# A change to a kernel

A Trainium2 kernel in raw Bass. Each change is traced through the code before it is run; then its result is given, and at the end why.

## The inputs

From the reference program:

~~~python
kernel_name = 'mk_conv_preact_d4_conv_nchw1024_r4_d56de8'
~~~

The reference program's inputs, by name, type and shape:

~~~text
x: float32 [8, 256, 16, 16]
L0_conv_conv_w: float32 [256, 281]
L0_conv_conv_b: float32 [256]
L1_conv_w_qkv: float32 [24, 8]
L1_conv_b_qkv: float32 [24]
L2_conv_W: float32 [256, 256]
L2_conv_gamma: float32 [1]
L3_conv_gate_w: float32 [8, 256]
L3_conv_w1: float32 [8, 256, 256]
L3_conv_w2: float32 [8, 256, 256]
L3_conv_w3: float32 [8, 256, 256]
~~~

## The kernel

This version passes the check below. Parts that the changes do not touch are left out, as marked.

~~~python
import concourse.bass as bass
from concourse import mybir
from contextlib import ExitStack
def conv_stack_kernel(nc, x, conv_wT, conv_cT, conv_b, qkv_blocks, qk_bias, v_bias, gram_wT, gamma,
                      gate_wT, w13T, w2T, identity, ones, group_ones, edge_mask, expert_rank,
                      before, tables,
                      out):
    fp32, bf16 = mybir.dt.float32, mybir.dt.bfloat16
    ALU, ACT, AX = mybir.AluOpType, mybir.ActivationFunctionType, mybir.AxisListType.X
    AXY = mybir.AxisListType.XY
    B, C, SIDE = x.shape[0], x.shape[1], x.shape[2]
    N = SIDE * SIDE
    P = 128
    H = C // P
    T = B * N
    TILES = T // P
    CH = 512
    NCH = T // CH
    BPC = CH // N
    GROUP = 8
    K = 5
    NK = K * K
    REACH = (K // 2) * (SIDE + 1)
    WIN = 2 * REACH + 1
    ROW = P + 2 * REACH
    HEADS, D = 32, C // 32
    PARTS = 3
    KR = PARTS * PARTS * D
    HPG = 4
    NG = HEADS // HPG
    UPG = HPG * 4
    UNITS = NG * UPG
    UW = B * P
    ER = 8
    LAG = 5
    RS = 4
    SLOT = 3
    BQ = B // 2
    E = gate_wT.shape[1]
    TOP = 2
    PAIRS = TOP * TILES
    SLOTS = (TOP * T + E * (P - 1)) // P
    YROWS = T + P
    YR = 4
    EPS = 1e-5
    ROUND = 1.5 * 2.0 ** 23
    EPS_NORM2 = 1e-24
    gram_dram = nc.dram_tensor("gram_rows", (TILES, P, ROW), fp32, kind="Internal").ap()
    part_dram = nc.dram_tensor("qk_parts", (2, PARTS, C, T), bf16, kind="Internal").ap()
    row_dram = nc.dram_tensor("token_rows", (YROWS, C + E), fp32, kind="Internal").ap()
    y_dram = nc.dram_tensor("pair_rows", (TOP * T + SLOTS * P, C), fp32, kind="Internal").ap()
    ctx = ExitStack()
    with ctx:
        def sb(name, shape, dt=fp32):
            return ctx.enter_context(nc.sbuf_tensor(name, shape, dt))
        def sem(name):
            return ctx.enter_context(nc.semaphore(name))
        def view(t, off, dims, rows=P):
            width = 1
            for s in t.shape[1:]:
                width *= s
            return bass.AP(t, off, [[width, rows]] + [list(d) for d in dims])
        x_res = sb("x_res", [P, H, T])
        x_hat = sb("x_hat", [P, H, T])
        work = sb("work", [P, H * T])
        e_ring = sb("e_ring", [P, ER, UW])
        scratch = sb("scratch", [P, 6144])
        q_stack = sb("q_stack", [KR, HPG, T], bf16)
        k_stack = sb("k_stack", [KR, HPG, T], bf16)
        v_slot = sb("v_slot", [P, B * H, HPG, HPG * D])
        w13_sb = sb("w13_sb", [P, H, E * 2 * C])
        w2_sb = sb("w2_sb", [P, H, E * C])
# ... lines 73 to 95 left out
        slot_e = sb("slot_e", [P, SLOTS + 1], mybir.dt.int32)
        SPC = H * BPC
        stats = sb("stats", [P, NCH, SPC, 6])
        gn = sb("gn", [P, NCH, 4, SPC])
        gn_tmp = sb("gn_tmp", [P, SPC])
        m_bf = sb("m_bf", [P, 2, P], bf16)
        ps = ctx.enter_context(nc.psum_tensor("ps", [P, 8, CH], fp32))
        TPC = CH // P
        rnorm = scratch[:, 0:CH]
        GST = CH
        BAND = GST + 2 * TPC * ROW
        COR = BAND + TILES * WIN
        YB = COR + TILES * NK
        cor_t = view(e_ring, 0, [[1, T]], rows=NK)
        o_sb = scratch[:, 0:CH]
        parts = scratch[:, :].bitcast(bf16).rearrange("p (s a t) -> p s a t", s=2, a=PARTS)
        s_sum = x_hat[:, 0, 0:2 * P].rearrange("p (s n) -> p s n", s=2)
        s_ln = x_hat[:, 0, 2 * P:4 * P].rearrange("p (s n) -> p s n", s=2)
        s_inv = x_hat[:, 0, CH:CH + RS * P].rearrange("p (s n) -> p s n", s=RS)
        rest = e_ring[:, 2:4, :].rearrange("p a (s c) -> p (a s) c", s=2)
        xt = e_ring[:, 0, :].rearrange("p (s n c) -> p s n c", s=2, n=2)
        xxt = e_ring[:, 1, :].rearrange("p (s n c) -> p s n c", s=2, n=2)
        cx = e_ring[:, 2, :].rearrange("p (s n c) -> p s n c", s=2, n=2)
        rows = work[:, :].rearrange("p (t c) -> p t c", t=TILES)
        SEC = PAIRS * SLOTS
        hot_lo = e_ring[:, 0:2, :].rearrange("p a b -> p (a b)").bitcast(bf16).rearrange("p (j n) -> p j n", j=PAIRS)
        hot_hi = e_ring[:, 2:4, :].rearrange("p a b -> p (a b)").bitcast(bf16)[:, 0:3 * SEC].rearrange(
            "p (s j k) -> p s j k", s=3, j=PAIRS)
        XR = 8
        x_rows = view(e_ring, 5 * UW, [[C + E, XR], [1, C + E]])
        x_turned = view(e_ring, 4 * UW, [[C, 2], [1, C]])
        gelu1 = view(e_ring, 4 * UW + 2 * C, [[C, 2], [1, C]])
        gated = view(scratch, 4096, [[C, 2], [1, C]])
        gated_t = view(scratch, 4096 + 2 * C, [[C, 2], [1, C]])
        y_rows = view(scratch, 4096 + 4 * C, [[C, 4], [1, C]])
        y_back = [buf.rearrange("p (t c) -> p t c", t=TILES) for buf in (work[:, :], x_hat[:, :].rearrange("p h t -> p (h t)"))]
        COL = 11 * TILES * E
        POS, HI, LO = (COL + 128 + i * PAIRS for i in range(3))
        START = COL + 128 + 3 * PAIRS
        TILE_N = START + 4 * E
        OWN = TILE_N + E
        EXPERT = OWN + SLOTS * E
        EMPTY = EXPERT + SLOTS
        GATE = EMPTY + SLOTS
        OWN_GATE = GATE + SLOTS
        AWAY = OWN_GATE + E
        RANK = 32
        HUGE = 3.0e38
        v_all = work[:, :].rearrange("p (t c) -> p t c", t=TILES)
        GN_BANK = (5, 5, 7, 7)
        CONV_BANK = ((6, 7), (1, 4))
        def bank(i):
            return ps[:, i, :]
        def s_view(off, *dims):
            return view(scratch, off, dims)
        x_in = [sem(f"x_in{c}") for c in range(NCH)]
        first_in, conv_in, consts_in, w_in = sem("first_in"), sem("conv_in"), sem("consts_in"), sem("w_in")
        pool_init = sem("pool_init")
        gn_sums = [sem(f"gn_sums{k}") for k in range(4)]
        gn_group, gn_var, gn_rstd, gn_coef = (sem("gn_" + n) for n in ("group", "var", "rstd", "coef"))
        xhat_act, xhat_dve = sem("xhat_act"), sem("xhat_dve")
        dve_chain, act_chain = sem("dve_chain"), sem("act_chain")
        sq_done, n2_done, n2_floor, rn_done, fn_done = (sem(n) for n in ("sq_done", "n2_done", "n2_floor", "rn_done", "fn_done"))
        gram_done, gram_row = sem("gram_done"), sem("gram_row")
        gram_out = [sem(f"gram_out{c}") for c in range(NCH)]
        band_in = [sem(f"band_in{c}") for c in range(NCH)]
        parts_out = [sem(f"parts_out{n}") for n in range(4 * H)]
        cor_done, cor_tr, cor_t_done, y_done, relu_done, x1_done = (
            sem(n) for n in ("cor_done", "cor_tr", "cor_t_done", "y_done", "relu_done", "x1_done"))
        qk_done, part1, rest_done, part2, part3 = (
            sem(n) for n in ("qk_done", "part1", "rest_done", "part2", "part3"))
        v_done, v_stored = sem("v_done"), sem("v_stored")
        stack_in = [sem(f"stack_in{i}") for i in range(HPG)]
        scores_done, max_done, sub_done, exp_done, sum_done, ln_done = (
            sem(n) for n in ("scores_done", "max_done", "sub_done", "exp_done", "sum_done", "ln_done"))
        r_done, norm_done, pv_done = (sem(n) for n in ("r_done", "norm_done", "pv_done"))
        v_slot_ready = [sem(f"v_slot_ready{i}") for i in range(HPG)]
        acc_out, acc_tr, x2_added = (sem(n) for n in ("acc_out", "acc_tr", "x2_added"))
        tr2_done, xt_done, cx_done, cx_out, xx_done, xx_out, o_done, x3_done, xsum_done = (
            sem(n) for n in ("tr2_done", "xt_done", "cx_done", "cx_out", "xx_done", "xx_out", "o_done", "x3_done",
                             "xsum_done"))
        logits_done, logits_read, shifted, gate_exp, comb_done, gate_own, gate_done = (
# ... lines 178 to 191 left out
        def slot_steps(eng, step):
            inside = lambda k: not isinstance(k, int) or 0 <= k < SLOTS
            for s in range(7):
                step(s, s, inside)
            with eng.Fori(0, (SLOTS - 7) // XR) as i:
                for r in range(7, 7 + XR):
                    step(i * XR + r, r % XR, inside)
            for s in range(SLOTS, SLOTS + 3):
                step(s, s % XR, inside)
        def attention_steps(eng, step):
            for u in range(UPG):
                step(u, u, u, 0, lambda k: k <= u)
            with eng.Fori(0, (NG - 2) // SLOT) as t:
                for j in range(1, SLOT + 1):
                    for u in range(UPG):
                        step(t * (SLOT * UPG) + (j * UPG + u), j * UPG + u, u, t * SLOT + j, lambda k: True)
            for u in range(UPG):
                step((NG - 1) * UPG + u, (NG - 1) * UPG + u, u, NG - 1, lambda k: True)
            for u in range(LAG):
                step(UNITS + u, UNITS + u, u, NG, lambda k: k > u)
        def score_banks(v):
            return ps[:, 2 * (v % SLOT):2 * (v % SLOT) + 2, :]
        def later_than(U, k):
            return not isinstance(U, int) or U >= k
        assert (SLOTS - 7) % XR == 0 and (NG - 2) % SLOT == 0 and UPG % ER == 0
        block = ctx.enter_context(nc.Block())
        FIRST, CONV, LATER = 3, 4, 9
        @block.sync
        def _(sp):
            for c in range(NCH):
                for h in range(H):
                    sp.dma_start(x_res[:, h, c * CH:(c + 1) * CH].rearrange("p (b n) -> p b n", b=BPC),
                                 x[c * BPC:(c + 1) * BPC, h * P:(h + 1) * P].rearrange("b p y x -> p b (y x)")
                                 ).then_inc(x_in[c], 16)
                if c == 0:
                    for dst, src in ((conv_wT_sb[:], conv_wT.rearrange("h p o -> p h o")), (mask_sb[:], edge_mask),
                                     (conv_cT_sb[:], conv_cT), (conv_b_sb[:], conv_b)):
                        sp.dma_start(dst, src).then_inc(conv_in, 16)
            later = ((qkv_sb[:], qkv_blocks.rearrange("s p o -> p s o")), (qk_bias_sb[:], qk_bias), (v_bias_sb[:], v_bias),
                     (gram_wT_sb[:], gram_wT.rearrange("h p o -> p h o")), (gamma_sb[:], gamma),
                     (gate_sb[:], gate_wT.rearrange("(h p) e -> p h e", p=P)), (rank_sb[:], expert_rank),
                     (before_sb[:], before), (tab[:], tables))
            for dst, src in later:
                sp.dma_start(dst, src).then_inc(consts_in, 16)
            sp.wait_ge(pool_init, 2)
            zeros = v_slot[:, :].rearrange("p a h d -> p (a h d)")
            sp.dma_start(row_dram[T:YROWS], zeros[:, 0:C + E]).then_inc(zero_out, 16)
            for c in range(NCH):
                sp.wait_ge(gram_row, TPC * (c + 1))
                sp.dma_start(gram_dram[c * TPC:(c + 1) * TPC].rearrange("t p r -> p t r"),
                             view(scratch, GST + (c % 2) * TPC * ROW, [[ROW, TPC], [1, ROW]])
                             ).then_inc(gram_out[c], 16)
                sp.wait_ge(gram_out[c], 16)
                skew = bass.AP(gram_dram.tensor, c * TPC * P * ROW, [[ROW + 1, P], [P * ROW, TPC], [1, WIN]])
                sp.dma_start(view(scratch, BAND + c * TPC * WIN, [[WIN, TPC], [1, WIN]]), skew
                             ).then_inc(band_in[c], 16)
            def load_stack(g, i):
                row = (g * HPG + i) * D * T
                for a in range(PARTS):
                    rows_a = slice(a * PARTS * D, (a + 1) * PARTS * D)
                    q_src = bass.AP(part_dram.tensor, row, [[C * T, PARTS], [T, D], [1, T]])
                    k_src = bass.AP(part_dram.tensor, row + (PARTS + a) * C * T, [[0, PARTS], [T, D], [1, T]])
                    sp.dma_start(q_stack[rows_a, i, :], q_src).then_inc(stack_in[i], 16)
                    sp.dma_start(k_stack[rows_a, i, :], k_src).then_inc(stack_in[i], 16)
            for n in range(4 * H):
                sp.wait_ge(part3, NCH // 2 * (n + 1))
                h, s, cols = n // 4, n // 2 % 2, slice(n % 2 * (T // 2), (n % 2 + 1) * (T // 2))
                dst = bass.AP(part_dram.tensor, (s * PARTS * C + h * P) * T + n % 2 * (T // 2), [[T, P], [C * T, PARTS], [1, T // 2]])
                sp.dma_start(dst, parts[:, s, :, cols]).then_inc(parts_out[n], 16)
                if n == 3:
                    for i in range(4):
                        sp.wait_ge(parts_out[i], 16)
                    for i in range(HPG):
                        load_stack(0, i)
            for n in range(4, 8):
                sp.wait_ge(parts_out[n], 16)
            for i in range(HPG):
                sp.wait_ge(scores_done, 4 * (i + 1))
                load_stack(1, i)
            with sp.Fori(1, NG - 1) as g:
                for i in range(HPG):
                    sp.wait_ge(scores_done, g * UPG + 4 * (i + 1))
                    load_stack(g + 1, i)
            for c in range(NCH):
                sp.wait_ge(row_done, BPC * (c + 1))
                sp.dma_start(row_dram[c * CH:(c + 1) * CH, 0:C].rearrange("(t p) c -> p t c", p=P),
                             rows[:, c * TPC:(c + 1) * TPC]).then_inc(row_out, 16)
            sp.wait_ge(comb_done, 1)
            sp.dma_start(row_dram[0:T, C:C + E].rearrange("(t p) e -> p t e", p=P),
                         s_view(7 * TILES * E, [E, TILES], [1, E])).then_inc(row_out, 16)
            for i in range(YR):
                sp.wait_ge(y_out[i], 16 * ((SLOTS - i + YR - 1) // YR))
            for b in range(B):
                for k in range(TOP):
                    sp.dma_start(y_back[k][:, H * b:H * (b + 1)],
                                 y_dram[k * T + b * N:k * T + (b + 1) * N].rearrange("(t p) c -> p t c", p=P)
                                 ).then_inc(y_in[b], 16)
            for b in range(B):
                sp.wait_ge(x4_done, b + 1)
                sp.dma_start(out[b].rearrange("(h p) y x -> p h (y x)", p=P),
                             x_res[:, :, b * N:(b + 1) * N]).then_inc(out_done, 16)
            sp.wait_ge(out_done, 16 * B)
        @block.gpsimd
        def _(pool):
            nc.gpsimd.memset(view(scratch, GST, [[1, 2 * TPC * ROW]]), 0.0).then_inc(pool_init, 1)
            nc.gpsimd.memset(v_slot[:], 0.0).then_inc(pool_init, 1)
            pool.wait_ge(pool_init, 2)
            for n in range(2 * H * NCH):
                s, c = n // NCH, n % NCH
                pool.wait_ge(part2, n + 1)
                nc.gpsimd.tensor_tensor(parts[:, s % 2, 2, c * CH:(c + 1) * CH], rest[:, n % 4],
                                        parts[:, s % 2, 1, c * CH:(c + 1) * CH], ALU.subtract).then_inc(part3, 1)
            def weights(U, u):
                pool.wait_ge(r_done, U + 1)
                ev = e_ring[:, u % ER, :]
                nc.gpsimd.tensor_tensor(ev, ev, view(x_hat, CH + (u % RS) * P, [[0, BQ], [1, P], [0, 2]]), ALU.mult
                                        ).then_inc(norm_done, 1)
            with pool.Fori(0, NG) as g:
                for u in range(UPG):
                    weights(g * UPG + u, u)
            for b in range(B):
                pool.wait_ge(xhat_act, B * 2 + b + 1)
                pool.wait_ge(xhat_dve, B * 2 + b + 1)
                nc.gpsimd.tensor_tensor(x_res[:, :, b * N:(b + 1) * N], x_res[:, :, b * N:(b + 1) * N],
                                        x_hat[:, :, b * N:(b + 1) * N], ALU.add).then_inc(xsum_done, 1)
            pool.wait_ge(tiles_hot, 1)
            nc.gpsimd.tensor_tensor(hot_hi[:, 0], hot_hi[:, 2], view(tab, TILE0, [[1, PAIRS], [0, SLOTS]]),
                                    ALU.mult).then_inc(tiles_scaled, 1)
            pool.wait_ge(plan_done, 1)
            pool.wait_ge(row_out, 16 * (NCH + 1))
            pool.wait_ge(zero_out, 16)
            def gather(k):
                if k >= XR:
                    pool.wait_ge(xtr_done, k - XR + 1)
                    pool.wait_ge(gate_done, k - XR + 1)
                nc.gpsimd.indirect_dma_start(out=x_rows[:, k % XR], out_offset=None, in_=row_dram[:, :],
                                             in_offset=bass.IndirectOffsetOnAxis(ap=slot_x[:, k:k + 1], axis=0)
                                             ).then_inc(xr_in[k % XR], 16)
            for k in range(XR):
                gather(k)
            for k in range(SLOTS):
                pool.wait_ge(ye_out, k + 1)
                if k == 0:
                    pool.wait_ge(plan_done, 2)
                nc.gpsimd.indirect_dma_start(out=y_dram[:, :], in_=y_rows[:, k % YR], in_offset=None,
                                             out_offset=bass.IndirectOffsetOnAxis(ap=slot_y[:, k:k + 1], axis=0)
                                             ).then_inc(y_out[k % YR], 16)
                if k + XR < SLOTS:
                    gather(k + XR)
        @block.scalar
        def _(act):
            chain = [0]
            def link(ins):
                chain[0] += 1
                ins.then_inc(act_chain, 1)
                act.wait_ge(act_chain, chain[0])
            for dst, src in ((group_sb[:], group_ones), (ones_sb[:], ones), (ident[:], identity)):
                act.dma_start(dst, src).then_inc(first_in, 16)
            def power(dst, src, done):
                link(nc.scalar.activation(dst, src, ACT.Ln))
                nc.scalar.activation(dst, dst, ACT.Exp, scale=-0.5).then_inc(done, 1)
            def deviation(k, c):
                act.wait_ge(gn_var, NCH * k + c + 1)
                power(gn[:, c, 2], gn[:, c, 1], gn_rstd)
            def normalise(k, c):
                act.wait_ge(gn_coef, NCH * k + c + 1)
                for i in range(BPC):
                    cols = slice((c * BPC + i) * N, (c * BPC + i + 1) * N)
                    nc.scalar.activation(x_hat[:, 0, cols], x_res[:, 0, cols], ACT.Identity,
                                         bias=gn[:, c, 3, i:i + 1], scale=gn[:, c, 2, i:i + 1]).then_inc(xhat_act, 1)
# ... lines 362 to 364 left out
            def squares_of(c):
                act.wait_ge(xhat_act, BPC * (c + 1))
                act.wait_ge(xhat_dve, BPC * (c + 1))
                nc.scalar.activation(view(work, c * CH, [[T, H], [1, CH]]), x_hat[:, :, c * CH:(c + 1) * CH],
                                     ACT.Square).then_inc(sq_done, 1)
            def gram_rows(c):
                for t in range(TPC):
                    i, hb = c * TPC + t, t % 2
                    act.wait_ge(gram_done, i + 1)
                    if i == 0:
                        act.wait_ge(pool_init, 1)
                    if t == 0 and c >= 2:
                        act.wait_ge(gram_out[c - 2], 16)
                    off = GST + (c % 2) * TPC * ROW + t * ROW + (0 if hb else REACH)
                    nc.scalar.activation(view(scratch, off, [[1, ROW - REACH]]), ps[:, 2 + i % 2, 0:ROW - REACH],
                                         ACT.Copy).then_inc(gram_row, 1)
            def turned_correlations(d):
                act.wait_ge(cor_tr, d + 1)
                nc.scalar.activation(cor_t[:, d * CH:(d + 1) * CH], ps[0:NK, 0, :], ACT.Copy).then_inc(cor_t_done, 1)
            def conv_out(d):
                if d == 0:
                    act.wait_ge(conv_in, 16 * CONV)
                for o in range(H):
                    act.wait_ge(y_done, H * d + o + 1)
                    if d >= 1:
                        act.wait_ge(x1_done, d)
                    nc.scalar.activation(view(scratch, YB + o * CH, [[1, CH]]), bank(CONV_BANK[d % 2][o]), ACT.Relu,
                                         bias=conv_b_sb[:, o:o + 1]).then_inc(relu_done, 1)
            deviation(0, 0)
            normalise(0, 0)
            squares_of(0)
            act.wait_ge(x_in[NCH - 1], 16 * H)
            for dst, src in ((w13_sb[:, 0, :], w13T[0]), (w13_sb[:, 1, :], w13T[1]), (w2_sb[:, 0, :], w2T[0]), (w2_sb[:, 1, :], w2T[1])):
                act.dma_start(dst, src).then_inc(w_in, 16)
            for t in range(NCH + 1):
                if t < NCH:
# ... lines 401 to 407 left out
                    squares_of(t + 1)
                if 0 <= t - 1 < NCH:
                    turned_correlations(t - 1)
                if 0 <= t - 2:
                    deviation(1, t - 2)
                    normalise(1, t - 2)
                if 0 <= t - 1 < NCH:
                    conv_out(t - 1)
            act.wait_ge(consts_in, 16 * LATER)
            nc.scalar.activation(before_bf[:], before_sb[:], ACT.Copy).then_inc(act_chain, 1)
            nc.scalar.activation(ones_bf[:], ones_sb[:], ACT.Copy).then_inc(act_chain, 1)
            chain[0] += 2
            def second_part(n):
                s, c = n // NCH, n % NCH
                act.wait_ge(rest_done, n + 1)
                nc.scalar.activation(parts[:, s % 2, 1, c * CH:(c + 1) * CH], rest[:, n % 4], ACT.Copy).then_inc(part2, 1)
            for n in range(2 * H * NCH):
                s, c = n // NCH, n % NCH
                if c % 2 == 0 and s >= 2:
                    act.wait_ge(parts_out[2 * (s - 2) + c // 2], 16)
                act.wait_ge(qk_done, n + 1)
                nc.scalar.activation(parts[:, s % 2, 0, c * CH:(c + 1) * CH], bank(n % 4), ACT.Identity,
                                     bias=qk_bias_sb[:, s % 2:s % 2 + 1]).then_inc(part1, 1)
                if n == 0:
                    deviation(1, NCH - 1)
                    normalise(1, NCH - 1)
                if n >= 1:
                    second_part(n - 1)
            second_part(2 * H * NCH - 1)
            def fill_v(g, i):
                nc.scalar.activation(view(v_slot, i * (HPG * D + D), [[HPG * HPG * D, B * H], [1, D]]),
                                     view(work, g * (HPG * D) + i * D, [[C, B * H], [1, D]]),
                                     ACT.Copy).then_inc(v_slot_ready[i], 1)
            def exponentials(U, v, u):
                act.wait_ge(sub_done, U + 1)
                if later_than(U, ER):
                    act.wait_ge(pv_done, U - ER + 1)
                nc.scalar.activation(e_ring[:, u % ER, :], score_banks(v), ACT.Exp).then_inc(exp_done, 1)
            def logarithm(U, u):
                act.wait_ge(sum_done, U + 1)
                nc.scalar.activation(s_ln[:, u % 2], s_sum[:, u % 2], ACT.Ln).then_inc(ln_done, 1)
            def inverse(U, u):
                act.wait_ge(ln_done, U + 1)
                if later_than(U, RS):
                    act.wait_ge(norm_done, U - RS + 1)
                nc.scalar.activation(s_inv[:, u % RS], s_ln[:, u % 2], ACT.Exp, scale=-1.0).then_inc(r_done, 1)
            def evacuate(g):
                act.wait_ge(pv_done, g * UPG)
                nc.scalar.activation(o_sb, bank(6), ACT.Copy).then_inc(acc_out, 1)
            def attention_step(U, v, u, g, has):
                if has(1):
                    exponentials(U - 1, v - 1, (u - 1) % UPG)
                if has(2):
                    logarithm(U - 2, (u - 2) % UPG)
                    inverse(U - 2, (u - 2) % UPG)
                if u == LAG - 1 and has(LAG):
                    evacuate(g)
                if u in (0, 1, 2, LAG) and has(u + 1) and has(0):
                    i = min(u, HPG - 1)
                    act.wait_ge(pv_done, g * UPG - 4 * (HPG - 1 - i))
                    fill_v(g, i)
            act.wait_ge(v_stored, TILES)
            act.wait_ge(pool_init, 2)
            act.wait_ge(part3, 2 * H * NCH)
            for i in range(HPG):
                fill_v(0, i)
            attention_steps(act, attention_step)
            deviation(2, 0)
            normalise(2, 0)
            def row_copy(j):
                act.wait_ge(rtr_done, j + 1)
                nc.scalar.activation(rows[:, 2 * j:2 * j + 2], ps[:, 5, :].rearrange("p (t c) -> p t c", t=2),
                                     ACT.Copy).then_inc(row_done, 1)
            for b in range(B + 1):
                if b < B:
                    act.wait_ge(tr2_done, b + 1)
                    nc.scalar.activation(xt[:, b % 2], bank(b % 2), ACT.Copy).then_inc(xt_done, 1)
                    act.wait_ge(xx_done, b + 1)
                    if b >= 2:
                        act.wait_ge(o_done, b - 1)
                    nc.scalar.activation(xxt[:, b % 2], bank(2), ACT.Copy).then_inc(xx_out, 1)
                if b + 1 < NCH:
                    deviation(2, b + 1)
# ... lines 491 to 505 left out
            def slot_step(s, r, body):
                if body(s):
                    act.wait_ge(xtr_done, s + 1)
                    if not isinstance(s, int) or s >= 2:
                        act.wait_ge(h_done, s - 1)
                    nc.scalar.activation(x_turned[:, r % 2], ps[:, 2 + r % 2, 0:C], ACT.Copy).then_inc(xt_out, 1)
                if body(s - 1):
                    act.wait_ge(h_done, s)
# ... lines 514 to 516 left out
                if body(s - 2):
                    act.wait_ge(gtr_done, s - 1)
                    if not isinstance(s, int) or s >= 4:
                        act.wait_ge(ye_done, s - 3)
                    nc.scalar.activation(gated_t[:, r % 2], ps[:, 4 + r % 2, 0:C], ACT.Copy).then_inc(gt_done, 1)
            slot_steps(act, slot_step)
        @block.vector
        def _(dve):
            chain = [0]
            def count(ins):
                chain[0] += 1
                ins.then_inc(dve_chain, 1)
            def link(*all_ins):
                for ins in all_ins:
                    count(ins)
                dve.wait_ge(dve_chain, chain[0])
            def statistics(k, c):
                for h in range(H):
                    for i in range(BPC):
                        b = c * BPC + i
                        count(nc.vector.bn_stats(stats[:, c, h * BPC + i], x_res[:, h, b * N:(b + 1) * N]))
                dve.wait_ge(dve_chain, chain[0])
                square, mean, scaled = (view(stats, c * SPC * 6 + i, [[6, SPC], [3, 2]]) for i in range(3))
                link(nc.vector.tensor_tensor(square, mean, mean, ALU.mult))
                nc.vector.scalar_tensor_tensor(out=square, in0=scaled, scalar=2.0 / N, in1=square, op0=ALU.mult,
                                               op1=ALU.add).then_inc(gn_sums[k], 1)
            def variance(k, c):
                dve.wait_ge(gn_group, NCH * k + c + 1)
                pg = view(ps, GN_BANK[k] * CH, [[2, SPC], [1, 2]])
                mean, var = gn[:, c, 0], gn[:, c, 1]
                link(nc.vector.tensor_copy(mean, pg[:, :, 1]))
                link(nc.vector.tensor_tensor(gn_tmp[:], mean, mean, ALU.mult))
                link(nc.vector.tensor_tensor(var, pg[:, :, 0], gn_tmp[:], ALU.subtract))
                nc.vector.tensor_scalar(var, var, 0.0, EPS, ALU.max, ALU.add).then_inc(gn_var, 1)
# ... lines 551 to 563 left out
            def floor_of_norms(c):
                dve.wait_ge(n2_done, c + 1)
                nc.vector.tensor_scalar(rnorm, bank(0), EPS_NORM2, None, ALU.max).then_inc(n2_floor, 1)
            def unit_vectors(c):
                nc_cols = slice(c * CH, (c + 1) * CH)
                dve.wait_ge(rn_done, c + 1)
                nc.vector.tensor_tensor(view(work, c * CH, [[T, H], [1, CH]]), x_hat[:, :, nc_cols],
                                        view(scratch, 0, [[0, H], [1, CH]]), ALU.mult).then_inc(fn_done, 1)
                dve.wait_ge(fn_done, c + 1)
            def correlations(d):
                dve.wait_ge(band_in[d], 16)
                if d == 0:
                    dve.wait_ge(conv_in, 16 * CONV)
                nc.vector.tensor_tensor(view(scratch, COR + d * TPC * NK, [[NK, TPC], [K, K], [1, K]]),
                                        view(scratch, BAND + d * TPC * WIN, [[WIN, TPC], [1, K], [SIDE, K]]),
                                        view(mask_sb, 0, [[0, TPC], [1, K], [0, K]]), ALU.mult).then_inc(cor_done, 1)
            def add_conv(d):
                dve.wait_ge(relu_done, H * (d + 1))
                xr = x_res[:, :, d * CH:(d + 1) * CH]
                nc.vector.tensor_tensor(xr, xr, view(scratch, YB, [[CH, H], [1, CH]]), ALU.add).then_inc(x1_done, 1)
                dve.wait_ge(x1_done, d + 1)
            dve.wait_ge(x_in[0], 16 * H)
# ... lines 586 to 605 left out
                if t + 2 < NCH:
                    dve.wait_ge(x_in[t + 2], 16 * H)
                    statistics(0, t + 2)
                if t + 1 < NCH:
                    second_half(0, t + 1)
                if 0 <= t - 2:
                    variance(1, t - 2)
                    second_half(1, t - 2)
            dve.wait_ge(consts_in, 16 * LATER)
            for n in range(2 * H * NCH):
                s, c = n // NCH, n % NCH
                dve.wait_ge(part1, n + 1)
                if n >= 4:
                    dve.wait_ge(part3, n - 3)
                nc.vector.scalar_tensor_tensor(out=rest[:, n % 4], in0=bank(n % 4), scalar=qk_bias_sb[:, s % 2:s % 2 + 1],
                                               in1=parts[:, s % 2, 0, c * CH:(c + 1) * CH], op0=ALU.add,
                                               op1=ALU.subtract).then_inc(rest_done, 1)
                dve.wait_ge(v_done, n + 1)
                nc.vector.tensor_tensor(v_all[:, n].rearrange("p (r d) -> p r d", d=D),
                                        ps[:, 6 + n % 2, 0:C].rearrange("p (r d) -> p r d", d=D),
                                        view(v_bias_sb, 0, [[0, HEADS], [1, D]]), ALU.add).then_inc(v_stored, 1)
            def by_position(ap):
                return ap.rearrange("p (q n k) -> p n q k", q=BQ, k=2)
            def maximum(U, v, u):
                dve.wait_ge(scores_done, U + 1)
                if later_than(U, 2):
                    dve.wait_ge(sub_done, U - 1)
                nc.vector.tensor_reduce(m_bf[:, u % 2], by_position(score_banks(v).rearrange("p a c -> p (a c)")), AXY, ALU.max
                                        ).then_inc(max_done, 1)
            def total(U, u):
                dve.wait_ge(exp_done, U + 1)
                if later_than(U, 2):
                    dve.wait_ge(ln_done, U - 1)
                nc.vector.tensor_reduce(s_sum[:, u % 2], by_position(e_ring[:, u % ER, :]), AXY, ALU.add).then_inc(sum_done, 1)
            def add_heads(g, group):
                dve.wait_ge(acc_tr, group)
                xr = view(x_res, g * (HPG * D) - HPG * D, [[T, H], [N, B], [1, HPG * D]])
                nc.vector.tensor_tensor(xr, xr, view(ps, 7 * CH, [[N, H], [HPG * D, B], [1, HPG * D]]),
                                        ALU.add).then_inc(x2_added, 1)
            def attention_step(U, v, u, g, has):
                if has(0):
                    maximum(U, v, u)
                if has(1):
                    total(U - 1, (u - 1) % UPG)
                if u == LAG + 2 and has(LAG + 3):
                    add_heads(g, g)
            attention_steps(dve, attention_step)
# ... lines 653 to 660 left out
                def per_token(i):
                    return s_view(i * TILES * E + c * TPC * E, [E, tiles], [1, E])
                def column(i):
                    return s_view(COL + i * TILES + c * TPC, [1, tiles], [0, E])
                def best(logit, top, hot):
                    col, first = (s_view(COL + i * TILES + c * TPC, [1, tiles]) for i in (top, 2))
                    link(nc.vector.tensor_reduce(col, per_token(logit), AX, ALU.max))
                    link(nc.vector.tensor_tensor(per_token(3), per_token(logit), column(top), ALU.is_equal))
                    link(nc.vector.tensor_tensor(per_token(3), per_token(3), view(rank_sb, 0, [[0, tiles], [1, E]]), ALU.mult))
                    link(nc.vector.tensor_reduce(first, per_token(3), AX, ALU.max))
                    link(nc.vector.tensor_tensor(per_token(hot), per_token(3), column(2), ALU.is_equal))
# ... lines 672 to 716 left out
            def col(i):
                return s_view(COL + i * TILES, [1, TILES])
            def per_token(i):
                return s_view(i * TILES * E, [E, TILES], [1, E])
            def column(i):
                return s_view(COL + i * TILES, [1, TILES], [0, E])
            def starts(buf, back, *dims):
                return s_view(START + buf * 2 * E + E - back, *(dims or ([1, E],)))
            nc.vector.tensor_tensor(col(3), col(1), col(0), ALU.subtract).then_inc(shifted, 1)
            count(nc.vector.memset(starts(0, E, [1, 4 * E]), 0.0))
            dve.wait_ge(ranks_done, NCH)
# ... lines 728 to 782 left out
            def slot_step(s, r, body):
                if body(s):
# ... lines 785 to 787 left out
                    nc.vector.tensor_tensor(s_view(OWN_GATE, [1, E]), x_rows[:, r, C:C + E],
                                            view(scratch, s * E + OWN, [[1, E]]), ALU.mult).then_inc(gate_own, 1)
                    dve.wait_ge(gate_own, s + 1)
                    nc.vector.tensor_reduce(view(scratch, s + GATE, [[1, 1]]), s_view(OWN_GATE, [1, E]), AX, ALU.add
# ... lines 792 to 798 left out
                if body(s - 3):
# ... lines 800 to 802 left out
                    nc.vector.tensor_scalar(y_rows[:, (r + 1) % YR], ps[:, 6 + (r + 1) % 2, 0:C],
                                            view(scratch, (s - 3) + GATE, [[1, 1]]), None, ALU.mult).then_inc(ye_out, 1)
            slot_steps(dve, slot_step)
            for i in range(B + 1):
# ... lines 807 to 817 left out
        def _(pe):
            def group_norm(k, c):
                q = NCH * k + c
                pe.wait_ge(gn_sums[k], c + 1)
                if q >= 1:
                    pe.wait_ge(gn_var, q)
                for i in range(2):
                    last = nc.tensor.matmul(view(ps, GN_BANK[k] * CH, [[2, SPC], [1, 2]]), group_sb[:],
                                            stats[:, c, :, 3 * i:3 * i + 2], start=(i == 0), stop=(i == 1))
                last.then_inc(gn_group, 1)
            def normed(k, b):
                pe.wait_ge(xhat_act, B * k + b + 1)
                pe.wait_ge(xhat_dve, B * k + b + 1)
            pe.wait_ge(first_in, 16 * FIRST)
            def norms(c):
                pe.wait_ge(sq_done, c + 1)
                for h in range(H):
                    last = nc.tensor.matmul(bank(0), ones_sb[:], work[:, h * T + c * CH:h * T + (c + 1) * CH],
                                            start=(h == 0), stop=(h == H - 1))
                last.then_inc(n2_done, 1)
            def gram(c):
                pe.wait_ge(fn_done, c + 1)
                for t in range(TPC):
                    i, hb = c * TPC + t, t % 2
                    if i >= 2:
                        pe.wait_ge(gram_row, i - 1)
                    q0 = (i // 2) * N + (P - REACH if hb else 0)
                    for h in range(H):
                        last = nc.tensor.matmul(ps[:, 2 + i % 2, 0:ROW - REACH], work[:, h * T + i * P:h * T + (i + 1) * P],
                                                work[:, h * T + q0:h * T + q0 + ROW - REACH],
                                                start=(h == 0), stop=(h == H - 1))
                    last.then_inc(gram_done, 1)
            def conv_features(d, o):
                if d == 0:
                    pe.wait_ge(conv_in, 16 * CONV)
                if d >= 2:
                    pe.wait_ge(relu_done, H * (d - 2) + o + 1)
                for h in range(H):
                    nc.tensor.matmul(bank(CONV_BANK[d % 2][o]), conv_wT_sb[:, h, o * P:(o + 1) * P],
                                     x_hat[:, h, d * CH:(d + 1) * CH], start=(h == 0), stop=False)
            def turn_correlations(d):
                pe.wait_ge(cor_done, d + 1)
                pe.wait_ge(n2_floor, min(d + 2, NCH))
                for t in range(TPC):
                    last = nc.tensor.transpose(ps[0:NK, 0, t * P:(t + 1) * P],
                                               view(scratch, COR + (d * TPC + t) * NK, [[1, NK]]), ident[:])
                last.then_inc(cor_tr, 1)
            def conv_correlations(d):
                pe.wait_ge(cor_t_done, d + 1)
                for o in range(H):
                    nc.tensor.matmul(bank(CONV_BANK[d % 2][o]), conv_cT_sb[:, o * P:(o + 1) * P], cor_t[:, d * CH:(d + 1) * CH],
                                     start=False, stop=True).then_inc(y_done, 1)
            group_norm(0, 0)
# ... lines 871 to 888 left out
            for n in range(2 * H * NCH):
# ... lines 890 to 893 left out
                normed(1, BPC * (c + 1) - 1)
                if n >= 4:
                    pe.wait_ge(rest_done, n - 3)
                nc.tensor.matmul(bank(n % 4), qkv_sb[:, s % 2], x_hat[:, h, c * CH:(c + 1) * CH],
                                 start=True, stop=True).then_inc(qk_done, 1)
                normed(1, n // 2)
                if n >= 2:
                    pe.wait_ge(v_stored, n - 1)
                for h in range(H):
                    last = nc.tensor.matmul(ps[:, 6 + n % 2, h * P:(h + 1) * P], x_hat[:, h, n * P:(n + 1) * P],
                                            qkv_sb[:, 2], start=True, stop=True)
                last.then_inc(v_done, 1)
            def scores(U, v, u, g):
                i, mh, nh = u // 4, (u // 2) % 2, u % 2
                if u % 4 == 0:
                    pe.wait_ge(stack_in[i], (g + 1) * (2 * PARTS * 16))
                if later_than(U, SLOT):
                    pe.wait_ge(exp_done, U - SLOT + 1)
                for b in range(B):
                    last = nc.tensor.matmul(view(ps, 2 * (v % SLOT) * CH + (b // 2) * (2 * P) + b % 2, [[2, P]]),
                                            k_stack[:, i, b * N + mh * P:b * N + (mh + 1) * P],
                                            q_stack[:, i, b * N + nh * P:b * N + (nh + 1) * P],
                                            start=(b % 4 == 0), stop=(b % 4 == 3), skip_group_check=True)
                last.then_inc(scores_done, 1)
            def subtract(U, v, u):
                pe.wait_ge(max_done, U + 1)
                for j in range(2):
                    last = nc.tensor.matmul(bank(2 * (v % SLOT) + j), ident_neg[:],
                                            view(m_bf, (u % 2) * P, [[0, BQ // 2], [1, P], [0, 2]]), start=False, stop=True,
                                            skip_group_check=True)
                last.then_inc(sub_done, 1)
            def product(U, u, g):
                i, mh, nh = u // 4, (u // 2) % 2, u % 2
                if u % 4 == 0:
                    pe.wait_ge(v_slot_ready[i], g + 1 if u < UPG - LAG else g)
                if u == 0 and later_than(U, 1):
                    pe.wait_ge(acc_out, g)
                pe.wait_ge(norm_done, U + 1)
                for b in range(B):
                    last = nc.tensor.matmul(ps[32 * (b % 4):32 * (b % 4) + 32, 6, (b // 4) * N + nh * P:(b // 4) * N + (nh + 1) * P],
                                            v_slot[:, b * H + mh, i, :],
                                            view(e_ring, (u % ER) * UW + (b // 2) * (2 * P) + b % 2, [[2, P]]),
                                            start=(u == 0 and b < 4), stop=(u == UPG - 1), skip_group_check=True)
                last.then_inc(pv_done, 1)
            def transpose_heads(group):
                pe.wait_ge(acc_out, group)
                for nh in range(H):
                    for j in range(2):
                        last = nc.tensor.transpose(ps[:, 7, (2 * nh + j) * P:(2 * nh + j + 1) * P],
                                                   o_sb[:, j * N + nh * P:j * N + (nh + 1) * P], ident[:])
                last.then_inc(acc_tr, 1)
            def attention_step(U, v, u, g, has):
                if has(0):
                    scores(U, v, u, g)
                if has(1):
                    subtract(U - 1, v - 1, (u - 1) % UPG)
                if has(LAG):
                    product(U - LAG, (u - LAG) % UPG, g)
                if u == LAG + 1 and has(LAG + 2):
                    transpose_heads(g)
            pe.wait_ge(rest_done, 2 * H * NCH)
# ... lines 955 to 958 left out
            def logits(c):
                normed(3, BPC * (c + 1) - 1)
                if c >= 1:
                    pe.wait_ge(logits_read, max(c - 1, 1))
                for t in range(c * TPC, (c + 1) * TPC):
                    for h in range(H):
                        last = nc.tensor.matmul(ps[:, 6, t * E:(t + 1) * E], x_hat[:, h, t * P:(t + 1) * P], gate_sb[:, h],
                                                start=(h == 0), stop=(h == H - 1))
                last.then_inc(logits_done, 1)
            def token_rows(b):
                normed(3, b)
                if b >= 1:
                    pe.wait_ge(row_done, b)
                for t in range(2):
                    for h in range(H):
                        last = nc.tensor.transpose(ps[:, 5, t * C + h * P:t * C + (h + 1) * P],
                                                   x_hat[:, h, (2 * b + t) * P:(2 * b + t + 1) * P], ident[:])
                last.then_inc(rtr_done, 1)
            def ranks(c):
                pe.wait_ge(mask_done, (1, 2, 2, 3)[c])
                if c == 0:
                    pe.wait_ge(gn_var, 4 * NCH)
                for t in range(c * TPC, (c + 1) * TPC):
                    nc.tensor.matmul(ps[:, 7, RANK + t * E:RANK + (t + 1) * E], before_bf[:], mask_bf[:, t],
                                     start=(t == 0), stop=True, skip_group_check=True)
                    last = nc.tensor.matmul(view(ps, 7 * CH + RANK + (t + 1) * E, [[E, TILES - t], [1, E]]), ones_bf[:],
                                            view(mask_bf, t * E, [[0, TILES - t], [1, E]]), start=False, stop=True,
                                            skip_group_check=True)
                last.then_inc(ranks_done, 1)
# ... lines 988 to 1094 left out
def _arrays(x, L0_conv_conv_w, L0_conv_conv_b, L1_conv_w_qkv, L1_conv_b_qkv, L2_conv_W, L2_conv_gamma,
# ... lines 1096 to 1098 left out
    C, P, D, S, K = 256, 128, 8, 16, 5
    E = L3_conv_w1.shape[0]
# ... lines 1101 to 1111 left out
    TILES, T = 16, 2048
    SLOTS = (2 * T + E * (P - 1)) // P
    place = np.arange(P)[:, None]
    tables = np.concatenate([np.broadcast_to(np.arange(P), (P, P)), np.broadcast_to(np.arange(SLOTS), (P, SLOTS)),
                             np.broadcast_to(np.tile(np.arange(TILES) * P, 2), (P, 2 * TILES)), place + 1, T + 1 + place], 1)
    return {
# ... lines 1118 to 1122 left out
        "qk_bias": np.stack([np.tile(b_qkv[:D], P // D), np.tile(b_qkv[D:2 * D], P // D)], 1),
# ... lines 1124 to 1137 left out
def kernel(**inputs):
# ... lines 1139 to 1144 left out
    for name, a in _arrays(**inputs).items():
        a = _np.ascontiguousarray(a)
        arrays[f"in_{name}_dram"] = a
        args.append(nc.dram_tensor(f"in_{name}_dram", a.shape, _mybir.dt.from_np(a.dtype), kind="ExternalInput").ap())
    shape = tuple(inputs["x"].shape)
    args.append(nc.dram_tensor("out_0_dram", shape, _mybir.dt.float32, kind="ExternalOutput").ap())
# ... lines 1151 to 1154 left out
~~~

## The check

Each version is built for the chip and then run in the instruction-level simulator with its race detector on. The run must end, and the outputs must be finite and agree with the reference within bounds. A version can fail by a data race, a semaphore race, a deadlock, NaN or inf, wrong values, a read of memory that it has not written, or a refusal by the build. The simulator fills memory that was never written with NaN and refuses most reads of bytes that still belong to an earlier tile.

## Change 1, to the kernel above

~~~diff
--- before.py
+++ after.py
@@ -46,7 +46,7 @@
     ROUND = 1.5 * 2.0 ** 23
     EPS_NORM2 = 1e-24
     gram_dram = nc.dram_tensor("gram_rows", (TILES, P, ROW), fp32, kind="Internal").ap()
-    part_dram = nc.dram_tensor("qk_parts", (2, PARTS, C, T), bf16, kind="Internal").ap()
+    part_dram = nc.dram_tensor("qk_parts", (2, C, PARTS, T), bf16, kind="Internal").ap()
     row_dram = nc.dram_tensor("token_rows", (YROWS, C + E), fp32, kind="Internal").ap()
     y_dram = nc.dram_tensor("pair_rows", (TOP * T + SLOTS * P, C), fp32, kind="Internal").ap()
     ctx = ExitStack()
@@ -108,11 +108,12 @@
         YB = COR + TILES * NK
         cor_t = view(e_ring, 0, [[1, T]], rows=NK)
         o_sb = scratch[:, 0:CH]
-        parts = scratch[:, :].bitcast(bf16).rearrange("p (s a t) -> p s a t", s=2, a=PARTS)
+        parts = [buf.bitcast(bf16).rearrange("p (s a t) -> p s a t", s=2, a=PARTS)
+                 for buf in (e_ring[:, 2:8, :].rearrange("p a b -> p (a b)"), scratch[:, :])]
         s_sum = x_hat[:, 0, 0:2 * P].rearrange("p (s n) -> p s n", s=2)
         s_ln = x_hat[:, 0, 2 * P:4 * P].rearrange("p (s n) -> p s n", s=2)
         s_inv = x_hat[:, 0, CH:CH + RS * P].rearrange("p (s n) -> p s n", s=RS)
-        rest = e_ring[:, 2:4, :].rearrange("p a (s c) -> p (a s) c", s=2)
+        rest = e_ring[:, 0:2, :].rearrange("p a (s c) -> p (a s) c", s=2)
         xt = e_ring[:, 0, :].rearrange("p (s n c) -> p s n c", s=2, n=2)
         xxt = e_ring[:, 1, :].rearrange("p (s n c) -> p s n c", s=2, n=2)
         cx = e_ring[:, 2, :].rearrange("p (s n c) -> p s n c", s=2, n=2)
@@ -159,7 +160,7 @@
         gram_done, gram_row = sem("gram_done"), sem("gram_row")
         gram_out = [sem(f"gram_out{c}") for c in range(NCH)]
         band_in = [sem(f"band_in{c}") for c in range(NCH)]
-        parts_out = [sem(f"parts_out{n}") for n in range(4 * H)]
+        parts_out = [sem(f"parts_out{n}") for n in range(2 * H)]
         cor_done, cor_tr, cor_t_done, y_done, relu_done, x1_done = (
             sem(n) for n in ("cor_done", "cor_tr", "cor_t_done", "y_done", "relu_done", "x1_done"))
         qk_done, part1, rest_done, part2, part3 = (
@@ -246,24 +247,32 @@
                 sp.dma_start(view(scratch, BAND + c * TPC * WIN, [[WIN, TPC], [1, WIN]]), skew
                              ).then_inc(band_in[c], 16)
             def load_stack(g, i):
-                row = (g * HPG + i) * D * T
+                row = (g * HPG + i) * D * PARTS * T
+                sp.dma_start(q_stack[:, i, :], bass.AP(part_dram.tensor, row, [[0, PARTS], [T, D * PARTS], [1, T]])
+                             ).then_inc(stack_in[i], 16)
                 for a in range(PARTS):
-                    rows_a = slice(a * PARTS * D, (a + 1) * PARTS * D)
-                    q_src = bass.AP(part_dram.tensor, row, [[C * T, PARTS], [T, D], [1, T]])
-                    k_src = bass.AP(part_dram.tensor, row + (PARTS + a) * C * T, [[0, PARTS], [T, D], [1, T]])
-                    sp.dma_start(q_stack[rows_a, i, :], q_src).then_inc(stack_in[i], 16)
-                    sp.dma_start(k_stack[rows_a, i, :], k_src).then_inc(stack_in[i], 16)
-            for n in range(4 * H):
-                sp.wait_ge(part3, NCH // 2 * (n + 1))
-                h, s, cols = n // 4, n // 2 % 2, slice(n % 2 * (T // 2), (n % 2 + 1) * (T // 2))
-                dst = bass.AP(part_dram.tensor, (s * PARTS * C + h * P) * T + n % 2 * (T // 2), [[T, P], [C * T, PARTS], [1, T // 2]])
-                sp.dma_start(dst, parts[:, s, :, cols]).then_inc(parts_out[n], 16)
-                if n == 3:
-                    for i in range(4):
-                        sp.wait_ge(parts_out[i], 16)
-                    for i in range(HPG):
-                        load_stack(0, i)
-            for n in range(4, 8):
+                    k_src = bass.AP(part_dram.tensor, row + C * PARTS * T + a * T, [[PARTS * T, D], [0, PARTS], [1, T]])
+                    sp.dma_start(k_stack[a * PARTS * D:(a + 1) * PARTS * D, i, :], k_src).then_inc(stack_in[i], 16)
+            def store_parts(h, s):
+                sp.dma_start(bass.AP(part_dram.tensor, (s * C + h * P) * PARTS * T, [[PARTS * T, P], [T, PARTS], [1, T]]),
+                             parts[h][:, s]).then_inc(parts_out[2 * h + s], 16)
+            for s in range(2):
+                sp.wait_ge(part3, NCH * (s + 1))
+                store_parts(0, s)
+            for a in range(PARTS):
+                rows_a = slice(a * PARTS * D, (a + 1) * PARTS * D)
+                q_src = parts[0][0:D, 0]
+                k_src = bass.AP(parts[0].tensor, 2 * H * UW + (PARTS + a) * T, [[H * ER * UW, D], [0, PARTS], [1, T]])
+                sp.dma_start(q_stack[rows_a, 0, :], q_src).then_inc(stack_in[0], 16)
+                sp.dma_start(k_stack[rows_a, 0, :], k_src).then_inc(stack_in[0], 16)
+            for n in range(2):
+                sp.wait_ge(parts_out[n], 16)
+            for i in range(1, HPG):
+                load_stack(0, i)
+            for s in range(2):
+                sp.wait_ge(part3, NCH * (s + 3))
+                store_parts(1, s)
+            for n in range(2, 4):
                 sp.wait_ge(parts_out[n], 16)
             for i in range(HPG):
                 sp.wait_ge(scores_done, 4 * (i + 1))
@@ -299,8 +308,8 @@
             for n in range(2 * H * NCH):
                 s, c = n // NCH, n % NCH
                 pool.wait_ge(part2, n + 1)
-                nc.gpsimd.tensor_tensor(parts[:, s % 2, 2, c * CH:(c + 1) * CH], rest[:, n % 4],
-                                        parts[:, s % 2, 1, c * CH:(c + 1) * CH], ALU.subtract).then_inc(part3, 1)
+                nc.gpsimd.tensor_tensor(parts[s // 2][:, s % 2, 2, c * CH:(c + 1) * CH], rest[:, n % 4],
+                                        parts[s // 2][:, s % 2, 1, c * CH:(c + 1) * CH], ALU.subtract).then_inc(part3, 1)
             def weights(U, u):
                 pool.wait_ge(r_done, U + 1)
                 ev = e_ring[:, u % ER, :]
@@ -420,13 +429,11 @@
             def second_part(n):
                 s, c = n // NCH, n % NCH
                 act.wait_ge(rest_done, n + 1)
-                nc.scalar.activation(parts[:, s % 2, 1, c * CH:(c + 1) * CH], rest[:, n % 4], ACT.Copy).then_inc(part2, 1)
+                nc.scalar.activation(parts[s // 2][:, s % 2, 1, c * CH:(c + 1) * CH], rest[:, n % 4], ACT.Copy).then_inc(part2, 1)
             for n in range(2 * H * NCH):
                 s, c = n // NCH, n % NCH
-                if c % 2 == 0 and s >= 2:
-                    act.wait_ge(parts_out[2 * (s - 2) + c // 2], 16)
                 act.wait_ge(qk_done, n + 1)
-                nc.scalar.activation(parts[:, s % 2, 0, c * CH:(c + 1) * CH], bank(n % 4), ACT.Identity,
+                nc.scalar.activation(parts[s // 2][:, s % 2, 0, c * CH:(c + 1) * CH], bank(n % 4), ACT.Identity,
                                      bias=qk_bias_sb[:, s % 2:s % 2 + 1]).then_inc(part1, 1)
                 if n == 0:
                     deviation(1, NCH - 1)
@@ -442,6 +449,10 @@
                 act.wait_ge(sub_done, U + 1)
                 if later_than(U, ER):
                     act.wait_ge(pv_done, U - ER + 1)
+                elif U == 2:
+                    act.wait_ge(stack_in[0], 2 * PARTS * 16)
+                    for s in range(2):
+                        act.wait_ge(parts_out[s], 16)
                 nc.scalar.activation(e_ring[:, u % ER, :], score_banks(v), ACT.Exp).then_inc(exp_done, 1)
             def logarithm(U, u):
                 act.wait_ge(sum_done, U + 1)
@@ -618,7 +629,7 @@
                 if n >= 4:
                     dve.wait_ge(part3, n - 3)
                 nc.vector.scalar_tensor_tensor(out=rest[:, n % 4], in0=bank(n % 4), scalar=qk_bias_sb[:, s % 2:s % 2 + 1],
-                                               in1=parts[:, s % 2, 0, c * CH:(c + 1) * CH], op0=ALU.add,
+                                               in1=parts[s // 2][:, s % 2, 0, c * CH:(c + 1) * CH], op0=ALU.add,
                                                op1=ALU.subtract).then_inc(rest_done, 1)
                 dve.wait_ge(v_done, n + 1)
                 nc.vector.tensor_tensor(v_all[:, n].rearrange("p (r d) -> p r d", d=D),
@@ -906,7 +917,7 @@
             def scores(U, v, u, g):
                 i, mh, nh = u // 4, (u // 2) % 2, u % 2
                 if u % 4 == 0:
-                    pe.wait_ge(stack_in[i], (g + 1) * (2 * PARTS * 16))
+                    pe.wait_ge(stack_in[i], (g + 1) * ((PARTS + 1) * 16) + (2 * 16 if i == 0 else 0))
                 if later_than(U, SLOT):
                     pe.wait_ge(exp_done, U - SLOT + 1)
                 for b in range(B):
~~~

### Trace

1. The diff, hunk by hunk.
 - `part_dram` becomes `(2, C, PARTS, T)`.
 - `parts` becomes a list: `parts[0]` on `e_ring` slots 2..7, `parts[1]` on `scratch`. `rest` moves to slots 0..1.
 - `parts_out` shrinks from 8 semaphores to 4.
 - The SP block gets a new `load_stack`, a new `store_parts`, and direct SBUF loads of head 0.
 - Pool, ACT and DVE index `parts[s // 2]`, and the ACT wait on `parts_out` in the projection loop goes.
 - `exponentials` gains waits at `U == 2`.
 - `scores` waits for a new count on `stack_in`.

2. Sizes. P=128, H=2, T=2048, CH=512, NCH=4, D=8, PARTS=3, C=256, UW=1024, ER=8. One `parts` buffer needs 2·3·2048 = 12288 bf16, which is 6144 fp32. `e_ring[:, 2:8]` holds 6·1024 = 6144 and `scratch` holds 6144. `rest` is 2·1024 split into 4 of 512. No allocation grows.

3. Does `rest` in slots 0..1 run over `cor_t`, which is `view(e_ring, 0, [[1, T]], rows=NK)`? The bytes are the same on partitions 0..24, and the old `rest` did not share them. The last reader is `conv_correlations(3)` on PE, whose matmuls raise `y_done` to 8. ACT's `conv_out(3)` runs `act.wait_ge(y_done, H * d + o + 1)`, 8 for o=1, at t=4, before the projection loop on that queue. DVE writes `rest` for n=0 only after `dve.wait_ge(part1, 1)`, and ACT raises `part1` after that wait. The Trainium skill's TensorE page says matmuls complete in program order, so 8 covers all earlier reads. The write is ordered through `part1`.

4. `rest` recycling: DVE n=4 rewrites chunk 0 after `part3 >= 1`, and Pool's n=0 subtraction is the last reader of that chunk. For n=15 it needs `part3 >= 12`, the instruction n=11. ACT's earlier read of chunk 0 precedes `part2`, which Pool waits for. Ordered.

5. Index mapping. n=0..3 gives s=0, so `parts[0][:,0]`; n=4..7 gives `parts[0][:,1]`; n=8..11 gives `parts[1][:,0]`; n=12..15 gives `parts[1][:,1]`. Stores wait for `part3` at 4, 8, 12, 16, exactly these ranges. Each `part3` follows `part2`, then `rest_done`, then `part1` for the same n, so all three parts of all four chunks are written when a store reads `parts[h][:, s]`. No unwritten byte is read.

6. Is the removed wait on `parts_out` still needed? It protected the s=0 and s=1 data from s=2 and s=3 overwriting one buffer. These now lie in `e_ring` and `scratch`, so that overwrite no longer exists. `scratch` is now first overwritten at n=8 instead of n=0, later on the same ACT queue, so its earlier users have at least the old order.

7. DRAM layout. A store writes at `(s*C + h*P)*PARTS*T`, partition stride 3T, part stride T: this is (s, channel, part, t). `load_stack` reads q at `(g*4+i)*8*3*T` as 3 repeats of 24 rows: row (a, d, p). k reads `C*PARTS*T + a*T` with `[[3T, 8],[0,3],[1,T]]`: row (a, d, repeat) holding part a. Each row multiplies q[p,d] by k[a,d], and the sum covers all nine pairs for each d. The old order was (a, p, d) for both operands; the contraction ignores that permutation.

8. Head 0 straight from SBUF. `parts[0][0:D, 0]` is 8 partitions by 3 by 2048, element order (d, p, t), into 24 rows of 2048: row (d, p), as in step 7. `k_src` starts at `2*H*UW` = 4096 bf16, which is fp32 element 2048, slot 2; then `(3+a)*2048` reaches s=1, part a. The row step `H*ER*UW` = 16384 bf16 equals 8192 fp32. The step of 0 is on a source, and the skill's DMA page lets a source repeat. Only dim 0 steps partitions, as that page demands. It needs `parts[0].tensor` to be the bf16 handle after `bitcast`; the constants are written for that, and the builder's behaviour is not printed. Both dtypes then match, so no cast is asked of SP. The loads follow the waits for `part3` 4 and 8, so their bytes are complete.

9. `stack_in` counts. For i=0 the first fill is 6 DMAs, 96; `scores` asks 1·64+32 = 96. Group 1 adds 4 DMAs: 160 = 2·64+32. Group 7 asks 8·64+32 = 544 = 96+7·64. For i=1..3, the first fill is 64, then 64 each. Can a later fill meet an earlier wait? `load_stack(1, 0)` is issued after `scores_done >= 4`, and PE's first scores waited for 96. `load_stack(g+1, i)` likewise follows group g's use. Counts cannot mix.

10. Do the exponentials overwrite `parts[0]` while DMAs read it? U=0 and U=1 write slots 0 and 1, formerly `rest`; ACT has passed `act.wait_ge(part3, 2 * H * NCH)`, 16, so all readers of `rest` are done. U=2 writes slot 2, the start of `parts[0]`. At U=2, `later_than(2, 8)` is false and the `elif` runs: `stack_in[0] >= 96`, `parts_out[0]` and `parts_out[1]` at 16. These cover the six direct loads and both stores. U=3..7 come later on the same queue. In the loop U is symbolic and takes the first branch, so the `elif` never compares a register. DVE's and Pool's reads of `parts[0]` are covered by `part3` 16.

11. `parts[1]` against `o_sb`, scratch columns 0..511: the first `evacuate` comes at step U=20, after `exponentials(19)`, hence after `scores` U=16, which needs `stack_in[0] >= 160`. SP issues those loads after `parts_out[2]` and `[3]` reach 16. The stores are finished when `o_sb` is written.

12. DRAM ordering and deadlock. `load_stack(0, 1..3)` follows `parts_out[0]` and `[1]`; later groups follow all four. SP waits for `part3` 12 and 16 before any wait for scores, and no projection instruction waits on SP now. ACT at U=2 waits for DMAs issued before SP's first wait on scores. No cycle appears.

13. Left out: lines 73 to 95, 178 to 191, 586 to 605, 890 to 893 and 955 to 958. No printed early use of slots 2..7 conflicts.

14. Weighing: the riskiest new access is ACT's exponential at U=2 into bytes that the direct loads and stores read, closed by the `elif U == 2` waits. The remaining doubt is how the builder takes the hand-built access pattern on the bitcast tensor. The forecast is a pass.

Verdict before the run: it passes the check (chance of passing: 85 in 100).

### Result

The version passed the check. It also gave the right result on a Trainium2 chip.

## Why change 1 passed

A near version failed with a data race:

~~~text
RaceCondition: Single-core race (core 0)
READ(scratch) without proper synchronization with prior op WRITE(scratch) which is Activation instruction #100, but this READ is only synchronized with Activation instructions through #99. The current op is SDMA packets on HWDGE queue of SP (qSPDynamicHW) engines 0,1,2,3,4,5,6,7 (#34 on engine 0).
Prior Instruction I-1018 : ACT Activation wait:S[qk_done]>=10 out=[dt.bfloat16@scratch_set+512:[[12288, 128], [1, 512]]] in=[dt.float32@ps_set+512:[[4096, 128], [1, 512]], dt.float32@qk_bias_sb_set:[[2, 128], [1, 1]], 1, 0] func=ActivationFunctionType.Identity  update:S[part1]++1
[cut]
~~~

From that version to this one (the hunks that bear on the fault; 5 others are left out):

~~~diff
--- before.py
+++ after.py
@@ -109,9 +109,10 @@
         cor_t = view(e_ring, 0, [[1, T]], rows=NK)
         o_sb = scratch[:, 0:CH]
-        parts = scratch[:, :].bitcast(bf16).rearrange("p (s a t) -> p s a t", s=2, a=PARTS)
+        parts = [buf.bitcast(bf16).rearrange("p (s a t) -> p s a t", s=2, a=PARTS)
+                 for buf in (e_ring[:, 2:8, :].rearrange("p a b -> p (a b)"), scratch[:, :])]
         s_sum = x_hat[:, 0, 0:2 * P].rearrange("p (s n) -> p s n", s=2)
         s_ln = x_hat[:, 0, 2 * P:4 * P].rearrange("p (s n) -> p s n", s=2)
         s_inv = x_hat[:, 0, CH:CH + RS * P].rearrange("p (s n) -> p s n", s=RS)
-        rest = e_ring[:, 2:4, :].rearrange("p a (s c) -> p (a s) c", s=2)
+        rest = e_ring[:, 0:2, :].rearrange("p a (s c) -> p (a s) c", s=2)
         xt = e_ring[:, 0, :].rearrange("p (s n c) -> p s n c", s=2, n=2)
         xxt = e_ring[:, 1, :].rearrange("p (s n c) -> p s n c", s=2, n=2)
@@ -247,28 +248,30 @@
                              ).then_inc(band_in[c], 16)
             def load_stack(g, i):
-                row = (g * HPG + i) * D * T
+                row = (g * HPG + i) * D * PARTS * T
+                sp.dma_start(q_stack[:, i, :], bass.AP(part_dram.tensor, row, [[0, PARTS], [T, D * PARTS], [1, T]])
+                             ).then_inc(stack_in[i], 16)
                 for a in range(PARTS):
-                    rows_a = slice(a * PARTS * D, (a + 1) * PARTS * D)
-                    q_src = bass.AP(part_dram.tensor, row, [[T, D], [C * T, PARTS], [1, T]])
-                    k_src = bass.AP(part_dram.tensor, row + (PARTS + a) * C * T, [[T, D], [0, PARTS], [1, T]])
-                    sp.dma_start(q_stack[rows_a, i, :], q_src).then_inc(stack_in[i], 16)
-                    sp.dma_start(k_stack[rows_a, i, :], k_src).then_inc(stack_in[i], 16)
-            def first_stack(i):
-                width = 2 * PARTS * T
-                for a in range(PARTS):
-                    rows_a = slice(a * PARTS * D, (a + 1) * PARTS * D)
-                    q_src = bass.AP(parts.tensor, i * D * width, [[width, D], [T, PARTS], [1, T]])
-                    k_src = bass.AP(parts.tensor, i * D * width + (PARTS + a) * T, [[width, D], [0, PARTS], [1, T]])
-                    sp.dma_start(q_stack[rows_a, i, :], q_src).then_inc(stack_in[i], 16)
-                    sp.dma_start(k_stack[rows_a, i, :], k_src).then_inc(stack_in[i], 16)
-            for n in range(4 * H):
-                sp.wait_ge(part3, NCH // 2 * (n + 1))
-                h, s, cols = n // 4, n // 2 % 2, slice(n % 2 * (T // 2), (n % 2 + 1) * (T // 2))
-                dst = bass.AP(part_dram.tensor, (s * PARTS * C + h * P) * T + n % 2 * (T // 2), [[T, P], [C * T, PARTS], [1, T // 2]])
-                sp.dma_start(dst, parts[:, s, :, cols]).then_inc(parts_out[n], 16)
-                if n == 3:
-                    for i in range(HPG):
-                        first_stack(i)
-            for n in range(8):
+                    k_src = bass.AP(part_dram.tensor, row + C * PARTS * T + a * T, [[PARTS * T, D], [0, PARTS], [1, T]])
+                    sp.dma_start(k_stack[a * PARTS * D:(a + 1) * PARTS * D, i, :], k_src).then_inc(stack_in[i], 16)
+            def store_parts(h, s):
+                sp.dma_start(bass.AP(part_dram.tensor, (s * C + h * P) * PARTS * T, [[PARTS * T, P], [T, PARTS], [1, T]]),
+                             parts[h][:, s]).then_inc(parts_out[2 * h + s], 16)
+            for s in range(2):
+                sp.wait_ge(part3, NCH * (s + 1))
+                store_parts(0, s)
+            for a in range(PARTS):
+                rows_a = slice(a * PARTS * D, (a + 1) * PARTS * D)
+                q_src = parts[0][0:D, 0]
+                k_src = bass.AP(parts[0].tensor, 2 * H * UW + (PARTS + a) * T, [[H * ER * UW, D], [0, PARTS], [1, T]])
+                sp.dma_start(q_stack[rows_a, 0, :], q_src).then_inc(stack_in[0], 16)
+                sp.dma_start(k_stack[rows_a, 0, :], k_src).then_inc(stack_in[0], 16)
+            for n in range(2):
+                sp.wait_ge(parts_out[n], 16)
+            for i in range(1, HPG):
+                load_stack(0, i)
+            for s in range(2):
+                sp.wait_ge(part3, NCH * (s + 3))
+                store_parts(1, s)
+            for n in range(2, 4):
                 sp.wait_ge(parts_out[n], 16)
             for i in range(HPG):
@@ -427,11 +430,9 @@
                 s, c = n // NCH, n % NCH
                 act.wait_ge(rest_done, n + 1)
-                nc.scalar.activation(parts[:, s % 2, 1, c * CH:(c + 1) * CH], rest[:, n % 4], ACT.Copy).then_inc(part2, 1)
+                nc.scalar.activation(parts[s // 2][:, s % 2, 1, c * CH:(c + 1) * CH], rest[:, n % 4], ACT.Copy).then_inc(part2, 1)
             for n in range(2 * H * NCH):
                 s, c = n // NCH, n % NCH
-                if c % 2 == 0 and s >= 2:
-                    act.wait_ge(parts_out[2 * (s - 2) + c // 2], 16)
                 act.wait_ge(qk_done, n + 1)
-                nc.scalar.activation(parts[:, s % 2, 0, c * CH:(c + 1) * CH], bank(n % 4), ACT.Identity,
+                nc.scalar.activation(parts[s // 2][:, s % 2, 0, c * CH:(c + 1) * CH], bank(n % 4), ACT.Identity,
                                      bias=qk_bias_sb[:, s % 2:s % 2 + 1]).then_inc(part1, 1)
                 if n == 0:
@@ -449,4 +450,8 @@
                 if later_than(U, ER):
                     act.wait_ge(pv_done, U - ER + 1)
+                elif U == 2:
+                    act.wait_ge(stack_in[0], 2 * PARTS * 16)
+                    for s in range(2):
+                        act.wait_ge(parts_out[s], 16)
                 nc.scalar.activation(e_ring[:, u % ER, :], score_banks(v), ACT.Exp).then_inc(exp_done, 1)
             def logarithm(U, u):
~~~

The place most easily broken is the direct SBUF source for head 0: SP's queue reads `parts[0]`, in `e_ring` slots 2..7, while other engines go on. Its first overwriter is the exponential for `U == 2`, into slot 2. The lines that hold it are `act.wait_ge(stack_in[0], 2 * PARTS * 16)`, 96 for six loads, and the two `parts_out` waits. U=3..7 follow on the same queue. The projections for s>=2 write `parts[1]`, in `scratch`, so they never touch these bytes.

The near version had one `parts` in `scratch`. `first_stack` read it on `stack_in`, but ACT's reuse waited only for `parts_out`, which counts the stores. Activation I-1018, waiting `qk_done>=10` (n=9, s=2, c=1), rewrote s=0, part 0 from element 512, with nothing ordering it after those reads. The message names the SP reader only by its queue and engines; engines 0 to 7 fit `first_stack`, whose 24-row destination and 8-row source give k=8 by the DMA page, where a 128-row store gives 16.

The rule, from code and message, and supported by the DMA page: a completion semaphore does not cover DMAs issued after the ones that increment it, so reuse of a buffer must be ordered after every DMA that reads it.

The trace in hindsight. Step 10 decided it: the waits at U=2 cover the six direct loads and both stores of half 0, and step 6 saw that the two halves no longer share a buffer. The recount gives `stack_in[0]` 96, 160 and 544, row step 16384 and offset 4096. The pass settles the doubt in steps 8 and 14 over the hand-built access pattern on `parts[0].tensor`. Step 13 rested on left-out lines.

To carry over. When a DMA is changed to read a staging buffer directly from SBUF, find the buffer's next writer and check that it waits, itself or through another engine's waits, for that DMA's own completion count as well as for the stores' count.
